# A change to a kernel

A Trainium2 kernel in raw Bass for eight cores. Each change is traced through the code before it is run; then its result is given, and at the end why.

## The inputs

From the reference program:

~~~python
kernel_name = 'mk_flamingo_gated_d2_seqx_r8_7cd373'
~~~

The reference program's inputs, by name, type and shape, before any split over the cores:

~~~text
x: float32 [4, 256, 256]
ctx_512: float32 [4, 256, 64]
g_xattn: float32 [2]
g_ffn: float32 [2]
L0_xattn_q_norm_w: float32 [256]
L0_xattn_k_norm_w: float32 [64]
L0_xattn_w_out: float32 [256, 256]
L0_ffn_w1: float32 [1024, 256]
L0_ffn_b1: float32 [1024]
L0_ffn_w2: float32 [256, 1024]
L0_ffn_b2: float32 [256]
L1_xattn_Wq: float32 [2048, 256]
L1_xattn_w_kc_q: float32 [16, 128, 192]
L1_xattn_w_kc_kv: float32 [16, 128, 64]
L1_xattn_W_qr: float32 [16, 192, 64]
L1_xattn_W_kr: float32 [16, 64, 64]
L1_xattn_Wo: float32 [256, 2048]
L1_ffn_router_w: float32 [64, 256]
L1_ffn_gate_up_proj: float32 [64, 128, 256]
L1_ffn_down_proj: float32 [64, 256, 64]
L1_ffn_shared_gate_w: float32 [64, 256]
L1_ffn_shared_up_w: float32 [64, 256]
L1_ffn_shared_down_w: float32 [256, 64]
L1_ffn_shared_expert_gate_w: float32 [1, 256]
~~~

## The kernel

This version passes the check below. Parts that the changes do not touch are left out, as marked.

~~~python
from contextlib import ExitStack
import numpy as np
import concourse.bass as bass
from concourse import mybir
ALU = mybir.AluOpType
ACT = mybir.ActivationFunctionType
AX = mybir.AxisListType
F32 = mybir.dt.float32
F32R = mybir.dt.float32r
BF16 = mybir.dt.bfloat16
P = 128
CORES = 8
SEQS, T, D = 4, 256, 256
HALVES = T // P
DC = 64
KD = D // P
KT = T // P
EPS = 1e-5
TINY = 1e-5
NEG = -1e30
ROUND = 12582912.0
QH, HD, GROUPS = 16, 16, 4
SETS = QH // GROUPS
STRIP = 2 * HD
HID = 1024
HK = HID // P
HALF = HID // 2
LH, LK, LQ, LR = 16, 128, 192, 64
HP = LH // 2
FCH = 2 * LQ // P
LHALF = LQ // 2
LREST = LHALF - DC
KEYW = 2 * P
# ... lines 34 to 39 left out
GW = KD * 2 * QI
# ... lines 41 to 53 left out
def offsets(table):
    at, out = 0, {}
# ... lines 56 to 61 left out
    own = [np.concatenate([lo[j, :DC], hi[j, :DC]]) for j in range(2)]
    return np.stack([*own, np.concatenate([lo[0, DC:], lo[1, DC:], hi[0, DC:], hi[1, DC:]])])
def shape_constants(half):
# ... lines 65 to 69 left out
        (at, w), into = (tabs[name], c) if name in tabs else (ropes[name], rope)
# ... lines 71 to 84 left out
    scale = f32(HD ** -0.5)
# ... lines 86 to 93 left out
    cos, sin = np.cos(aq), np.sin(aq)
    cross = np.concatenate([sin[:, LHALF:], -sin[:, :LHALF]], -1)
    for name, a in (("cosq", cos), ("sinq", cross)):
# ... lines 97 to 104 stand in the diff
           ("values", 4), ("output", 3), ("turned", 6), ("values", 5), ("output", 4), ("turned", 7), ("values", 6),
           ("output", 5), ("values", 7), ("output", 6), ("output", 7))
ACT_LAST = (("split", 8), ("reduced", 7), ("scores", 6), ("values", 3), ("scores", 7), ("split", 9), ("values", 4),
            ("values", 5), ("values", 6), ("values", 7))
POOL_LAST = (("scaled", 5), ("low", 7), ("scaled", 6), ("scaled", 7), ("low", 8), ("low", 9))
DVE_LAST = (("turned", 4), ("scores", 6), ("scores", 7), ("sums", 6), ("turned", 5), ("sums", 7), ("turned", 6), ("turned", 7))
LAST = HP + 1
# ... lines 112 to 122 stand in the diff
def folds_by(dve, end):
    return sum((n in FOLD_BY_DVE) == dve for n in range(end))
def last_fold_in(bank, end=FOLDS):
# ... lines 126 to 138 left out
def at_step(i, stage):
    p = i - LAG[stage]
    return (p,) if 0 <= p < HP else ()
def in_order(stages, i):
    return [(stage, p) for stage in stages for p in at_step(i, stage)]
class OwnSteps:
    def __init__(self, eng, sem):
        self.eng, self.sem, self.n = eng, sem, 0
# ... lines 147 to 150 left out
def flamingo_core(nc, x, keys_in, queries_in, consts, params, wout, w1, w2, fold_w, query_w, shared, experts, out):
# ... lines 152 to 158 left out
    with ExitStack() as stack:
        def sb(name, shape, dt=F32):
            return stack.enter_context(nc.sbuf_tensor(name, shape, dt))
        def sem(name):
            return stack.enter_context(nc.semaphore(name))
        pair_bank = [stack.enter_context(nc.psum_tensor(f"pair_bank{i}", [P, 2, 512], F32)) for i in range(4)]
        bank = [pair_bank[i // 2][:, i % 2, :] for i in range(8)]
        with ExitStack() as room:
            def rsb(name, shape, dt=F32):
                return room.enter_context(nc.sbuf_tensor(name, shape, dt))
            w_raw, ternary = rsb("w_raw", [P, 2, KD * HID]), rsb("ternary", [P, 2 * KD * HID], BF16)
            fold_raw, query_raw = rsb("fold_raw", [P, FOLD_QUADS * QW]), rsb("query_raw", [P, HP * QRW])
            own_quads = rsb("own_quads", [P, OWN_QUADS * QW])
            qk_room, mout = rsb("qk_room", [P, 3 * GW]), rsb("mout", [P, HP, D])
            qk = qk_room[:, 0:HP * KEYW].rearrange("p (h c) -> p h c", h=HP)
# ... lines 174 to 177 left out
        x_sb, kin, qin = sb("x_sb", [P, D]), sb("kin", [P, KINW]), sb("qin", [P, QINW])
        ctx_sb = kin[:, 0:KT * DC].rearrange("p (i d) -> p i d", d=DC)
        c_sb, par = sb("c_sb", [P, CONSTW]), sb("par", [P, PARW])
        tg = sb("tg", [P, 4])
        stats, mv = sb("stats", [P, 6]), sb("mv", [P, 2])
        var_eps, rstd, minus_rstd, x_sum, sq_sum = (sb(n, [P, 1]) for n in ("var_eps", "rstd", "minus_rstd", "x_sum", "sq_sum"))
        minus_half, squares = sb("minus_half", [P, 1]), sb("squares", [P, D])
        xn = sb("xn", [P, D])
        filler = sb("filler", [P, 2 * T], BF16)
        ones = sb("ones", [P, P])
        table_warm = sb("table_warm", [P, 8])
        def const(name):
            at, w = tabs[name]
            return c_sb[:, at:at + w]
        def param(name):
            for table, room in ((pars, par), (kins, kin), (qins, qin)):
                if name in table:
                    at, w = table[name]
                    return room[:, at:at + w]
        ident = const("ident")
# ... lines 198 to 202 left out
        set_probsT = [probsT_all[:, 2 * n:2 * n + 2].rearrange("p s j k t -> p (s j) k t") for n in range(2)]
        negmax = sb("negmax", [P, QH])
        w1q = ternary[:, 0:KD * HID].rearrange("p (k n) -> p k n", k=KD)
# ... lines 206 to 212 stand in the diff
        keys_c = sb("keys_c", [P, T])
        sh_sb = sb("sh_sb", [P, SHW])
        def lat(p, name):
            room, table, width = (fold_raw, fws, FW) if name in fws else (query_raw, qws, QRW)
            at, w = table[name]
# ... lines 218 to 220 left out
        def quad_place(q, part):
            for *room, count in quad_rooms:
                if q < count:
                    return room[part][:, q * QW:(q + 1) * QW]
                q -= count
        def quad(q):
# ... lines 227 to 232 stand in the diff
        with ExitStack() as room:
            def rsb(name, shape, dt=F32):
                return room.enter_context(nc.sbuf_tensor(name, shape, dt))
# ... lines 236 to 240 left out
            masked = [rsb(f"masked{n}", [P, GROUPS, T]) for n in range(2)]
            v_strips, one_strips = rsb("v_strips", [P, KT, 2, GROUPS, STRIP]), rsb("one_strips", [P, 2, STRIP])
            psum_inv = rsb("psum_inv", [P, P])
# ... lines 244 to 250 stand in the diff
            h_rnd = pre
            hmax2 = rsb("hmax2", [P, 2])
            hstep, hscale, hdeq = (rsb(n, [P, 1]) for n in ("hstep", "hscale", "hdeq"))
            hqT = rsb("hqT", [P, 2, HALF], BF16)
        with ExitStack() as room:
            hT = rsb("hT", [P, KD, P])
# ... lines 257 to 281 left out
        def across(a, n):
            return a.unsqueeze(1).broadcast_to([P, n, a.shape[-1]])
        x_in, kin_in, qin_in, ident_in, causal_in, par_in, c2_in = (
            sem(n) for n in ("x_in", "kin_in", "qin_in", "ident_in", "causal_in", "par_in", "c2_in"))
        w1_in, w2_in, wout_in, sh_in, stored = (sem(n) for n in ("w1_in", "w2_in", "wout_in", "sh_in", "stored"))
        fold_in, query_in = ([sem(f"{n}_in{p}") for p in range(HP)] for n in ("fold", "query"))
        e_in = [sem(f"e_in{q}") for q in range(QUADS)]
        dve_own, pool_own, act_own = sem("dve_own"), sem("pool_own"), sem("act_own")
        ones_ready, tg_ready = sem("ones_ready"), sem("tg_ready")
        k_var, k_root, a_var, a_root, strips_zero, v_ready = (
            sem(n) for n in ("k_var", "k_root", "a_var", "a_root", "strips_zero", "v_ready"))
        kr_ready, q_ready, kT_ready, keysT_sb, qT_ready, qT_sb_dve, qT_sb_act = (
            sem(n) for n in ("kr_ready", "q_ready", "kT_ready", "keysT_sb", "qT_ready", "qT_sb_dve", "qT_sb_act"))
        scores_ready, negmax_ready, exp_done, pT_ready, pT_sb_dve, pT_sb_act, sums_ready, pv_done = (
            sem(n) for n in ("scores_ready", "negmax_ready", "exp_done", "pT_ready", "pT_sb_dve", "pT_sb_act", "sums_ready",
                             "pv_done"))
        oT_sb, wout_done, x1_done = (sem(n) for n in ("oT_sb", "wout_done", "x1_done"))
# ... lines 299 to 312 stand in the diff
            sem(n) for n in ("ls_ready", "lneg_ready", "lexp_done", "linv_ready", "lscaled", "lpT_ready", "lpT_sb", "lpv_done"))
        ctxT_sb, lout_done = sem("ctxT_sb"), sem("lout_done")
        d_var, d_root, xd_ready, hTd_ready, hTd_dve, hTd_act = (
            sem(n) for n in ("d_var", "d_root", "xd_ready", "hTd_ready", "hTd_dve", "hTd_act"))
        logits_ready, rmax_ready, rexp_done, sgate_done = (
            sem(n) for n in ("logits_ready", "rmax_ready", "rexp_done", "sgate_done"))
        gate_ready, silu_done, act_ready, actT_ready, actT_sb, down_done, x4_done = (
            sem(n) for n in ("gate_ready", "silu_done", "act_ready", "actT_ready", "actT_sb", "down_done", "x4_done"))
        e_hi_ready, e_lo_pool, e_lo_dve, hT_hi_ready, hT_lo_ready = (
            sem(n) for n in ("e_hi_ready", "e_lo_pool", "e_lo_dve", "hT_hi_ready", "hT_lo_ready"))
        block = stack.enter_context(nc.Block())
        @block.sync
        def _(sp):
# ... lines 326 to 331 left out
            sp.dma_start(w_raw[:, 0], w1).then_inc(w1_in, 16)
            sp.dma_start(w_raw[:, 1], w2).then_inc(w2_in, 16)
            sp.dma_start(wout_sb[:], wout).then_inc(wout_in, 16)
            for p in range(1, 4):
                fold_weights(p)
            sp.dma_start(par[:], params).then_inc(par_in, 16)
            for p in range(4, HP):
                fold_weights(p)
            sp.dma_start(c_sb[:, CONSTS_EARLY:], consts[:, CONSTS_EARLY:]).then_inc(c2_in, 16)
            for p in range(HP):
                sp.dma_start(query_raw[:, p * QRW:(p + 1) * QRW], query_w[p]).then_inc(query_in[p], 16)
            sp.dma_start(sh_sb[:], shared).then_inc(sh_in, 16)
            raw = range(OWN_QUADS, OWN_QUADS + RAW_QUADS)
            for q in range(QUADS):
                if q in raw:
                    sp.wait_ge(wq_ready, 2)
                elif raw.stop <= q < raw.stop + FOLD_QUADS:
                    sp.wait_ge(folded, len(FOLD_KINDS) * min(((q - raw.stop + 1) * QW - 1) // FW + 1, HP))
                elif q >= raw.stop + FOLD_QUADS:
                    sp.wait_ge(lq_ready, ((q - raw.stop - FOLD_QUADS + 1) * QW - 1) // QRW + 1)
                sp.dma_start(quad(q), experts[q]).then_inc(e_in[q], 16)
            sp.wait_ge(x4_done, 1)
            sp.dma_start(out, x_sb[:]).then_inc(stored, 16)
            sp.wait_ge(stored, 16)
        @block.gpsimd
        def _(g):
            own = OwnSteps(g, pool_own)
            nc.gpsimd.memset(filler[:], 1.0).then_inc(ones_ready, 1)
            nc.gpsimd.memset(ones[:], 1.0).then_inc(ones_ready, 1)
# ... lines 361 to 385 left out
            for n in range(2):
                nc.gpsimd.tensor_copy(v_strips[:, :, n, :, n * HD:(n + 1) * HD], ctx_sb.rearrange("p i (g d) -> p i g d", d=HD)
# ... lines 388 to 397 stand in the diff
            g.wait_ge(w_scale_ready, 2)
            nc.gpsimd.tensor_scalar(w_raw[:, 1], w_raw[:, 1], w_scale[:, 1:2], ROUND, ALU.mult, ALU.add).then_inc(w_rounded, 1)
            g.wait_ge(x1_done, 1)
            nc.gpsimd.tensor_tensor(x_biased[:], x_sb[:], b2_gain[:], ALU.add).then_inc(x_biased_ready, 1)
            g.wait_ge(c2_in, 16)
            half = DC // 2
            cosk = const("cosk").rearrange("p (i d) -> p i d", d=DC)
            sink = const("sink").rearrange("p (i d) -> p i d", d=DC)
            for lo, other in ((0, half), (half, 0)):
                nc.gpsimd.tensor_tensor(kvtmp[:, :, lo:lo + half], ctx_sb[:, :, other:other + half],
                                        sink[:, :, lo:lo + half], ALU.mult)
# ... lines 409 to 419 stand in the diff
                    split_low(nc.gpsimd, n // 2, c * CHUNK, (c + 1) * CHUNK).then_inc(e_lo_pool, 1)
            def add_turned(p):
                if p < HP - 1:
# ... lines 423 to 443 left out
        def root(act, var_ready, root_ready):
            act.wait_ge(var_ready, 1)
            nc.scalar.activation(rstd[:], var_eps[:], ACT.Sqrt).then_inc(root_ready, 1)
        warmed = []
        def warm(func):
            n = len(warmed)
            warmed.append(func)
            nc.scalar.activation(table_warm[:, n:n + 1], ones[:, 0:1], func)
# ... lines 452 to 464 left out
        def _(act):
# ... lines 466 to 476 left out
            def copy_folds(point):
                for n in folds_at(point, False):
                    act.wait_ge(folded, n + 1)
                    home, src = fold_home(n)
                    nc.scalar.copy(home, src).then_inc(fold_act, 1)
# ... lines 482 to 484 left out
            nc.scalar.copy(qT[:, 2:4].rearrange("p s t -> p (s t)"), bank[6][:, 0:2 * P]).then_inc(qT_sb_act, 1)
            def exps(s):
                if s >= 2:
                    act.wait_ge(pT_ready, 2 * (s - 1))
                for g in range(GROUPS):
                    at = GROUPS * s + g
                    act.wait_ge(negmax_ready, at + 1)
                    nc.scalar.activation(set_probs[s % 2][:, g], masked[s % 2][:, g], ACT.Exp, bias=negmax[:, at:at + 1],
                                         scale=-1.0).then_inc(exp_done, 1)
            def evacuate_pT(s):
                act.wait_ge(pT_ready, 2 * s + 2)
                if s >= 2:
                    act.wait_ge(pv_done, s - 1)
# ... lines 498 to 507 stand in the diff
                    exps(s)
                if s == 0:
                    copy_folds("scores")
# ... lines 511 to 515 left out
            copy_folds("attn")
            def signs(n, rounded, lo, hi):
# ... lines 518 to 544 stand in the diff
                act.wait_ge(lneg_ready, p + 1)
                if p >= 4:
                    act.wait_ge(lpT_ready, p - 3)
                for j in range(2):
                    h = 2 * p + j
                    last = nc.scalar.activation(probs[p % 4][:, j], pair_bank[scores_pair(p)][:, j, 0:T], ACT.Exp, bias=lneg[:, h:h + 1],
                                                accum_out=lsum[:, h:h + 1])
# ... lines 552 to 562 left out
            def evacuate_ctx(p):
# ... lines 564 to 566 left out
                nc.scalar.copy(ctxT[p % 2][:], bank[values_bank(p)][:, 0:P]).then_inc(ctxT_sb, 1)
            def split_high(q, half):
                act.wait_ge(e_in[q], 16)
                if 5 <= q < 7:
                    act.wait_ge(qr_ready, HP)
                if 7 <= q < HI_SLOTS:
                    act.wait_ge(lout_done, HP)
                if q >= HI_SLOTS:
                    act.wait_ge(gate_ready, q - HI_SLOTS + 2)
                cols = slice(half * GW // 2, (half + 1) * GW // 2)
                nc.scalar.copy(quad_hi(q)[:, cols], quad(q)[:, cols]).then_inc(e_hi_ready, 1)
            stages_act = {"heads": evacuate_heads, "scores": exps_c, "values": evacuate_ctx, "reduced": evacuate_q}
# ... lines 579 to 586 stand in the diff
            nc.scalar.activation(squares[:], xn[:], ACT.Square, accum_out=sq_sum[:]).then_inc(d_var, 1)
            act.wait_ge(hTd_ready, 2)
            nc.scalar.copy(hT[:, 1], bank[4][:, 0:P]).then_inc(hTd_act, 1)
            act.wait_ge(hTd_dve, 1)
            act.wait_ge(hTd_act, 1)
            nc.scalar.copy(hT_hi[:].rearrange("p k t -> p (k t)"), hT[:].rearrange("p k t -> p (k t)")).then_inc(hT_hi_ready, 1)
            act.wait_ge(rmax_ready, 1)
            nc.scalar.activation(rexp[:], bank[6][:, 0:E], ACT.Exp, bias=rmax[:, 0:1], scale=rstd[:]).then_inc(rexp_done, 1)
            act.wait_ge(d_root, 2)
            nc.scalar.activation(sgate[:], bank[6][:, E:RW], ACT.Exp, scale=minus_rstd[:]).then_inc(sgate_done, 1)
# ... lines 597 to 626 left out
        def _(pe):
# ... lines 628 to 638 left out
            def copied_out(b, end=FOLDS):
                n = last_fold_in(b, end)
                if n is not None:
                    copy_done(n)
            def copy_done(n):
                by_dve = n in FOLD_BY_DVE
                pe.wait_ge(fold_dve if by_dve else fold_act, folds_by(by_dve, n + 1))
            def folds(point):
# ... lines 647 to 663 stand in the diff
                for _ in range(count):
                    nc.tensor.matmul(free_bank, filler[:, 0:P], filler[:], start=True, stop=True)
# ... lines 666 to 679 left out
            def scores(s):
# ... lines 681 to 690 left out
            def turn_probs(s, half):
                if s >= 1:
                    pe.wait_ge((pT_sb_dve, pT_sb_act)[half], s)
                dst = bank[4 + half].rearrange("p (j k t) -> p j k t", j=2, k=KT)
# ... lines 695 to 700 left out
            def sums_or_values(s, part):
                c, n = divmod(s, 2)
                if s == 0:
                    pe.wait_ge(v_ready, 4)
                    copied_out(6, FOLDED["scores"])
                if s == 2:
                    pe.wait_ge(negmax_ready, QH)
                pe.wait_ge(pT_sb_dve, s + 1)
                pe.wait_ge(pT_sb_act, s + 1)
                for k in range(KT):
                    for g in range(GROUPS):
                        stationary = one_strips[:, n] if part == 0 else v_strips[:, k, n, g]
                        last = nc.tensor.matmul((sums_place, nums_place)[part](c)[strip(g)], stationary,
                                                set_probsT[n][:, g, k], start=n == 0 and k == 0 and (part == 0 or c == 1),
                                                stop=(n == 1 and k == KT - 1), skip_group_check=True)
                if part == 1:
                    last.then_inc(pv_done, 1)
                elif n == 1:
                    last.then_inc(sums_ready, 1)
            def values(s):
                for part in range(2):
                    sums_or_values(s, part)
            scores(0)
            folds("scores")
            keep_clock(WARM["scores"], bank[5])
# ... lines 726 to 750 stand in the diff
                last = nc.tensor.matmul(bank[1][:, 0:D], oT[:, k], wout_sb[:, k], start=(k == 0), stop=(k == KD - 1))
                if k == 0:
# ... lines 753 to 812 stand in the diff
                wq = lat(p, "wq").rearrange("p (k j l) -> p k j l", k=KD, j=2)
                for j in range(2):
                    for dk in range(KD):
# ... lines 816 to 818 left out
            def queries(p):
                pe.wait_ge(heads_sb, p + 1)
                before = last_user(query_bank, p)
# ... lines 822 to 828 stand in the diff
                for c in range(4):
                    rows = slice(c * LREST, (c + 1) * LREST)
                    last = nc.tensor.matmul(dst[rows, 2 * P:3 * P], w[:, 2 * P + c * LREST:2 * P + (c + 1) * LREST], q[:, c % 2],
                                            start=True, stop=True)
                last.then_inc(lq_ready, 1)
            def reduced(p):
# ... lines 835 to 839 left out
                dst = bank[reduced_bank(p)]
# ... lines 841 to 849 left out
            def scores_c(p):
                if p == 0:
                    copied_out(0)
                    copied_out(1)
                    pe.wait_ge(keys_c_sb, 1)
                pe.wait_ge(q_pair_sb, p + 1)
                if p == HP - 1:
                    pe.wait_ge(heads_sb, HP)
# ... lines 858 to 862 left out
                last.then_inc(ls_ready, 1)
            def turn_probs_c(p):
# ... lines 865 to 870 stand in the diff
                        last = nc.tensor.transpose(dst[:, j, k], probs[p % 4][:, j, k * P:(k + 1) * P], ident)
                last.then_inc(lpT_ready, 1)
            def values_c(p):
# ... lines 874 to 876 left out
                elif p == HP - 1:
                    pe.wait_ge(q_pair_sb, HP)
# ... lines 879 to 885 left out
            def output(p):
# ... lines 887 to 890 left out
                nc.tensor.matmul(bank[3][:, 0:D], ctxT[p % 2][:], mout[:, p], start=(p == 0), stop=(p == HP - 1)
                                 ).then_inc(lout_done, 1)
# ... lines 893 to 900 stand in the diff
            pe.wait_ge(xd_ready, 1)
            for k in range(KD):
                nc.tensor.transpose(bank[5 - k][:, 0:P], xn[:, k * P:(k + 1) * P], ident).then_inc(hTd_ready, 1)
# ... lines 904 to 906 left out
            router = sha("router").rearrange("p (k e) -> p k e", k=KD)
# ... lines 908 to 934 left out
            def turn_act(n):
                pe.wait_ge(act_ready, n + 1)
                dst = bank[4 + n % 2]
# ... lines 938 to 945 left out
            def down(n):
# ... lines 947 to 951 left out
                for c in range(2):
                    at = GW + c * D
# ... lines 954 to 968 left out
        def statistics(own, var_ready):
            own(nc.vector.bn_stats(stats[:], x_sb[:]))
            own(nc.vector.bn_aggr(mv[:], stats[:]))
            nc.vector.tensor_scalar(var_eps[:], mv[:, 1:2], EPS, None, ALU.add).then_inc(var_ready, 1)
        def normalised(own, dve, root_ready, done):
            dve.wait_ge(root_ready, 1)
            own(nc.vector.reciprocal(rstd[:], rstd[:]))
            nc.vector.tensor_scalar(xn[:], x_sb[:], mv[:, 0:1], rstd[:], ALU.subtract, ALU.mult).then_inc(done, 1)
        @block.vector
        def _(dve):
# ... lines 979 to 1006 left out
            def maxima(s):
# ... lines 1008 to 1012 left out
                for g in range(GROUPS):
                    at = GROUPS * s + g
# ... lines 1015 to 1021 left out
            def normalise_sets(c):
# ... lines 1023 to 1027 left out
                nc.vector.tensor_tensor(oT[:, c], nums_place(c), psum_inv[:], ALU.mult).then_inc(oT_sb, 1)
            def copy_folds(point):
                for n in folds_at(point, True):
# ... lines 1031 to 1040 stand in the diff
                nc.vector.reciprocal(w_scale[:, n:n + 1], w_mean[:, n:n + 1]).then_inc(w_scale_ready, 1)
            maxima(0)
            copy_folds("scores")
            for s in range(SETS):
# ... lines 1045 to 1077 stand in the diff
                nc.vector.scalar_tensor_tensor(out=pre[:, n], in0=bank[n], scalar=adeq[:],
                                               in1=param("b1")[:, n * HALF:(n + 1) * HALF],
                                               op0=ALU.mult, op1=ALU.add).then_inc(pre_ready, 1)
# ... lines 1081 to 1083 left out
            dve.wait_ge(gelu_done, 2)
            own(nc.vector.tensor_reduce(hmax2[:, 1:2], hid[:, 1], AX.X, ALU.max, apply_absolute_value=True))
            own(nc.vector.tensor_scalar(hstep[:], hmax2[:, 1:2], hmax2[:, 0:1], 1.0 / 127.0, ALU.max, ALU.mult))
# ... lines 1087 to 1109 stand in the diff
                    dve.wait_ge(roped, p - 1)
                    dve.wait_ge(qr_ready, p - 1)
                src = bank[query_bank(p)][:, 0:FCH * P].rearrange("p (f t) -> p f t", f=FCH)
# ... lines 1113 to 1116 left out
                nc.vector.tensor_tensor(partner[low], src[high], sinq[high], ALU.mult).then_inc(lq_turned, 1)
                if p == HP - 1:
                    dve.wait_ge(lq_turned, HP)
                    nc.vector.tensor_tensor(mine[:], mine[:], partner[:], ALU.add).then_inc(last_roped, 1)
# ... lines 1121 to 1185 left out
def laid_out(f):
# ... lines 1187 to 1213 left out
    router = np.concatenate([f["L1_ffn_router_w"], f["L1_ffn_shared_expert_gate_w"]], 0)
# ... lines 1215 to 1227 left out
    queries, kw = rows(f["g_xattn"], f["g_ffn"], f["L0_xattn_q_norm_w"]), rows(f["L0_xattn_k_norm_w"])
# ... lines 1229 to 1245 left out
~~~

## The check

Each version is built for the chip and then run in the instruction-level simulator with its race detector on. The run must end, and the outputs must be finite and agree with the reference within bounds. A version can fail by a data race, a semaphore race, a deadlock, NaN or inf, wrong values, a read of memory that it has not written, or a refusal by the build. The simulator fills memory that was never written with NaN and refuses most reads of bytes that still belong to an earlier tile.

## Change 1, to the kernel above

~~~diff
--- before.py
+++ after.py
@@ -97,8 +97,8 @@
         put(name, pair_order(np.stack([a.T, a.T])).transpose(1, 0, 2))
     return c, rope
 LAG = {"heads": 0, "split": 1, "queries": 1, "reduced": 2, "scores": 3, "sums": 3, "scaled": 4, "turned": 5, "values": 6, "output": 7}
-PE_ORDER = ("heads", "turned", "scores", "queries", "output", "values", "reduced")
-ACT_ORDER = ("heads", "split", "scores", "values", "reduced")
+PE_ORDER = ("heads", "turned", "scores", "queries", "folds", "output", "values", "reduced")
+ACT_ORDER = ("heads", "folds", "split", "scores", "values", "reduced")
 POOL_ORDER = ("scaled", "queries")
 DVE_ORDER = ("turned", "scores", "queries", "sums")
 PE_LAST = (("turned", 4), ("scores", 6), ("reduced", 7), ("values", 3), ("scores", 7), ("output", 2), ("turned", 5),
@@ -112,11 +112,12 @@
 SPLIT_AT = {q - 1: q for q in range(AHEAD, QUADS)}
 FOLD_KINDS = ("keys", "output")
 FOLDS = HP * len(FOLD_KINDS)
-FOLDED = {"scores": 2, "attn": 3, "norm": 7, "h1": 12, "turned": 13, "y": 16}
+FOLDED = {"scores": 2, "attn": 3, "norm": 6, "aT": 7, "h1": 11, "y": 13, "step 2": 15, "step 3": 16}
 POINTS = list(FOLDED)
-FOLD_BANK = (7, 6, 7, 3, 4, 5, 7, 6, 3, 7, 0, 1, 6, 3, 0, 6)
-FOLD_BY_DVE = (0, 5, 6, 9, 10, 11, 15)
-WARM = {"start": 18, "scores": 1, "attn": 1, "norm": 1, "gelu": 2, "y": 1, "router": 3}
+FOLD_BANK = (7, 6, 7, 3, 4, 5, 7, 6, 3, 7, 2, 0, 3, 0, 1, 4)
+FOLD_BY_DVE = (0, 12)
+TURNED_BANK = (4, 5, 0, 1)
+WARM = {"start": 18, "scores": 1, "attn": 0, "norm": 0, "gelu": 3, "y": 0, "router": 3}
 def folds_before(point):
     n = POINTS.index(point)
     return FOLDED[POINTS[n - 1]] if n else 0
@@ -206,7 +207,8 @@
         w2q = ternary[:, KD * HID:].rearrange("p (k n) -> p k n", k=HK)
         w_abs = sb("w_abs", [P, 4])
         w_mean, w_scale = sb("w_mean", [P, 2]), sb("w_scale", [P, 2])
-        unround = sb("unround", [P, 1])
+        unround, rounding = sb("unround", [P, 1]), sb("rounding", [P, 1])
+        spread = sb("spread", [P, P])
         w2_gain, b2_gain = sb("w2_gain", [P, 1]), sb("b2_gain", [P, D])
         kvtmp = sb("kvtmp", [P, KT, DC])
         kv_r = sb("kv_r", [P, KT, 2 * DC])
@@ -227,6 +229,8 @@
             return quad_place(q, 0)
         def quad_lo(q):
             return quad_place(q, 1)
+        def spare_columns(n):
+            return mout[:, n:n + 2].rearrange("p h c -> p (h c)")
         def sha(name):
             at, w = shas[name]
             return sh_sb[:, at:at + w]
@@ -244,7 +248,7 @@
             oT = rsb("oT", [P, KD, P])
             wout_sb = rsb("wout_sb", [P, KD, D])
         with ExitStack() as room:
-            maxc, guard, step, ascale, adeq = (rsb(n, [P, 1]) for n in ("maxc", "guard", "step", "ascale", "adeq"))
+            maxc, step, ascale, adeq = (rsb(n, [P, 1]) for n in ("maxc", "step", "ascale", "adeq"))
             x_biased, a_rnd = rsb("x_biased", [P, D]), rsb("a_rnd", [P, D])
             aT = rsb("aT", [P, KD, P], BF16)
             pre, hid = rsb("pre", [P, 2, HALF]), rsb("hid", [P, 2, HALF])
@@ -299,14 +303,16 @@
         w_abs_act, w_abs_dve, w_sum_ready, w_scale_ready, w_rounded, unround_ready, wq_ready, x_biased_ready = (
             sem(n) for n in ("w_abs_act", "w_abs_dve", "w_sum_ready", "w_scale_ready", "w_rounded", "unround_ready", "wq_ready",
                              "x_biased_ready"))
-        b_var, b_root, a_rnd_ready, aT_ready, aT_sb = (
-            sem(n) for n in ("b_var", "b_root", "a_rnd_ready", "aT_ready", "aT_sb"))
+        xb_ready, b_var, b_root, a_rnd_ready, aT_ready, aT_sb = (
+            sem(n) for n in ("xb_ready", "b_var", "b_root", "a_rnd_ready", "aT_ready", "aT_sb"))
+        w_folded = sem("w_folded")
         h1_ready, pre_ready, gelu_done, h_rnd_ready, hT_turned, hqT_dve, hqT_act, y_ready, x2_done = (
             sem(n) for n in ("h1_ready", "pre_ready", "gelu_done", "h_rnd_ready", "hT_turned", "hqT_dve", "hqT_act",
                              "y_ready", "x2_done"))
         kv_ready, kvT_ready, keys_c_sb = (sem(n) for n in ("kv_ready", "kvT_ready", "keys_c_sb"))
         folded, fold_act, fold_dve = sem("folded"), sem("fold_act"), sem("fold_dve")
-        c_var, c_root, xc_ready, hT_ready, hT_sb = (sem(n) for n in ("c_var", "c_root", "xc_ready", "hT_ready", "hT_sb"))
+        c_var, xc_ready, hT_ready, hT_dve, hT_act, spread_ready, deviations, tables_ready = (
+            sem(n) for n in ("c_var", "xc_ready", "hT_ready", "hT_dve", "hT_act", "spread_ready", "deviations", "tables_ready"))
         heads_ready, heads_sb, lq_ready, lq_turned, roped, last_roped, qr_ready, q_pair_sb = (
             sem(n) for n in ("heads_ready", "heads_sb", "lq_ready", "lq_turned", "roped", "last_roped", "qr_ready", "q_pair_sb"))
         ls_ready, lneg_ready, lexp_done, linv_ready, lscaled, lpT_ready, lpT_sb, lpv_done = (
@@ -388,10 +394,33 @@
                                       ).then_inc(v_ready, 1)
                 nc.gpsimd.memset(one_strips[:, n, n * HD:(n + 1) * HD], 1.0).then_inc(v_ready, 1)
             nc.gpsimd.memset(unround[:], -ROUND).then_inc(unround_ready, 1)
+            nc.gpsimd.memset(rounding[:], ROUND).then_inc(unround_ready, 1)
+            def half_absolutes(dst, raw, spare):
+                own(nc.gpsimd.tensor_scalar(dst, raw, 0.0, -NEG, ALU.max, ALU.min))
+                own(nc.gpsimd.tensor_scalar(spare, raw, 0.5, 1.0, ALU.mult, ALU.mult))
+                own(nc.gpsimd.tensor_tensor(dst, dst, spare, ALU.subtract))
+            def fold_half(columns):
+                w = columns.shape[-1] // 2
+                return nc.gpsimd.tensor_tensor(columns[:, 0:w], columns[:, 0:w], columns[:, w:], ALU.add)
+            def inverse_deviation(sum_ready, root_ready):
+                g.wait_ge(sum_ready, 1)
+                own(nc.gpsimd.tensor_scalar(var_eps[:], sq_sum[:], 1.0 / D, D * D * EPS, ALU.mult, ALU.add))
+                last = nc.gpsimd.tensor_tensor(rstd[:], var_eps[:], minus_half[:], ALU.pow)
+                last.then_inc(root_ready, 1)
+            q = HID // 2
+            g.wait_ge(w1_in, 16)
+            half_absolutes(spare_columns(4), w_raw[:, 0, 2 * q:3 * q], spare_columns(6))
+            half_absolutes(spare_columns(6), w_raw[:, 0, 3 * q:4 * q], spare_columns(2))
+            own(nc.gpsimd.tensor_tensor(spare_columns(4), spare_columns(4), spare_columns(6), ALU.add))
+            fold_half(spare_columns(4)).then_inc(w_folded, 1)
+            g.wait_ge(w2_in, 16)
+            half_absolutes(spare_columns(6), w_raw[:, 1, 3 * q:4 * q], spare_columns(2))
+            fold_half(spare_columns(6)).then_inc(w_folded, 1)
             g.wait_ge(w_scale_ready, 1)
             for n in range(KD):
                 cols = w_raw[:, 0, n * HID:(n + 1) * HID]
                 nc.gpsimd.tensor_scalar(cols, cols, w_scale[:, 0:1], ROUND, ALU.mult, ALU.add).then_inc(w_rounded, 1)
+            inverse_deviation(b_var, b_root)
             g.wait_ge(par_in, 16)
             g.wait_ge(tg_ready, 1)
             own(nc.gpsimd.tensor_tensor(b2_gain[:], param("b2"), tg[:, 2:3].broadcast_to([P, D]), ALU.mult))
@@ -409,11 +438,10 @@
             own(nc.gpsimd.tensor_tensor(kv_r[:, :, 0:DC], ctx_sb, cosk, ALU.mult))
             own(nc.gpsimd.tensor_tensor(kv_r[:, :, 0:DC], kv_r[:, :, 0:DC], kvtmp[:], ALU.add))
             nc.gpsimd.tensor_copy(kv_r[:, :, DC:2 * DC], kv_r[:, :, 0:DC]).then_inc(kv_ready, 1)
-            def inverse_deviation(sum_ready, root_ready):
-                g.wait_ge(sum_ready, 1)
-                own(nc.gpsimd.tensor_scalar(var_eps[:], sq_sum[:], 1.0 / D, D * D * EPS, ALU.mult, ALU.add))
-                last = nc.gpsimd.tensor_tensor(rstd[:], var_eps[:], minus_half[:], ALU.pow)
-                last.then_inc(root_ready, 1)
+            g.wait_ge(c_var, 1)
+            own(nc.gpsimd.tensor_scalar(var_eps[:], sq_sum[:], 1.0 / D, D * D * EPS, ALU.mult, ALU.add))
+            own(nc.gpsimd.tensor_tensor(rstd[:], var_eps[:], minus_half[:], ALU.pow))
+            nc.gpsimd.tensor_scalar(spread[:], ident, rstd[:], 0.0, ALU.mult, ALU.add).then_inc(spread_ready, 1)
             def low_of_half(n):
                 g.wait_ge(e_hi_ready, n + 1)
                 for c in range(2 * (n % 2), 2 * (n % 2) + 2):
@@ -498,10 +526,12 @@
                 nc.scalar.copy(set_probsT[s % 2][:, 2:4].rearrange("p g k t -> p (g k t)"), bank[5]).then_inc(pT_sb_act, 1)
             def absolutes(n):
                 act.wait_ge(w1_in, 16)
-                spare = qk[:, HP // 2:].rearrange("p h c -> p (h c)")[:, 0:HID]
+                cols = (HID, 3 * HID // 2)[n]
+                spare = qk[:, 2:].rearrange("p h c -> p (h c)")[:, 0:cols]
                 if n > 0:
+                    act.wait_ge(w2_in, 16)
                     act.wait_ge(w_abs_act, n)
-                nc.scalar.activation(spare, w_raw[:, 0, n * HID:(n + 1) * HID], ACT.Abs, accum_out=w_abs[:, n:n + 1]
+                nc.scalar.activation(spare, w_raw[:, n, 0:cols], ACT.Abs, accum_out=w_abs[:, 2 * n:2 * n + 1]
                                      ).then_inc(w_abs_act, 1)
             for s in range(SETS + 1):
                 if s < SETS:
@@ -518,27 +548,31 @@
                 act.wait_ge(w_rounded, rounded)
                 return nc.scalar.activation(ternary[:, n * KD * HID + lo:n * KD * HID + hi], w_raw[:, n, lo:hi], ACT.Sign,
                                             bias=unround[:])
-            act.wait_ge(unround_ready, 1)
-            signs(0, 1, 0, HID)
+            warm(ACT.Gelu)
+            def squared(ready, done):
+                act.wait_ge(ready, 1)
+                nc.scalar.activation(squares[:], xn[:], ACT.Square, accum_out=sq_sum[:]).then_inc(done, 1)
+            act.wait_ge(unround_ready, 2)
+            signs(0, 1, 0, HID).then_inc(wq_ready, 1)
+            squared(xb_ready, b_var)
             signs(0, 2, HID, KD * HID).then_inc(wq_ready, 1)
-            warm(ACT.Sqrt)
-            act.wait_ge(b_var, 1)
-            nc.scalar.activation(guard[:], var_eps[:], ACT.Sqrt, scale=(TINY / 127.0) ** 2)
-            root(act, b_var, b_root)
+            act.wait_ge(w_abs_act, 2)
             copy_folds("norm")
-            warm(ACT.Gelu)
+            copy_folds("aT")
             for n in range(2):
                 act.wait_ge(pre_ready, n + 1)
                 nc.scalar.activation(hid[:, n], pre[:, n], ACT.Gelu).then_inc(gelu_done, 1)
+            signs(1, KD + 1, 0, KD * HID).then_inc(wq_ready, 1)
             copy_folds("h1")
-            signs(1, KD + 1, 0, KD * HID).then_inc(wq_ready, 1)
-            act.wait_ge(hT_turned, 2)
-            nc.scalar.activation(hqT[:, 1], bank[5], ACT.Copy, bias=-ROUND).then_inc(hqT_act, 1)
-            warm(ACT.Sqrt)
-            copy_folds("turned")
+            for n in range(2):
+                act.wait_ge(hT_turned, 2 * n + 2)
+                nc.scalar.activation(hqT[:, n, D:2 * D], bank[TURNED_BANK[2 * n + 1]][:, 0:D], ACT.Copy, bias=-ROUND
+                                     ).then_inc(hqT_act, 1)
             act.wait_ge(kvT_ready, 1)
-            nc.scalar.copy(keys_c[:], bank[5][:, 0:T]).then_inc(keys_c_sb, 1)
-            root(act, c_var, c_root)
+            nc.scalar.copy(keys_c[:], bank[1][:, 0:T]).then_inc(keys_c_sb, 1)
+            squared(xc_ready, c_var)
+            act.wait_ge(hT_ready, 2)
+            nc.scalar.copy(hT[:, 1], bank[5][:, 0:P]).then_inc(hT_act, 1)
             copy_folds("y")
             warm(ACT.Exp)
             def exps_c(p):
@@ -579,8 +613,12 @@
             stages_act["split"] = lambda n: split_high(*divmod(n, 2))
             for i in range(LAST):
                 for stage in ACT_ORDER:
-                    for p in at_step(i, stage):
-                        stages_act[stage](p)
+                    if stage == "folds":
+                        if f"step {i}" in FOLDED:
+                            copy_folds(f"step {i}")
+                    else:
+                        for p in at_step(i, stage):
+                            stages_act[stage](p)
             for stage, p in ACT_LAST:
                 stages_act[stage](p)
             act.wait_ge(xd_ready, 1)
@@ -647,17 +685,23 @@
                 for n in range(folds_before(point), FOLDED[point]):
                     p, kind = n // len(FOLD_KINDS), FOLD_KINDS[n % len(FOLD_KINDS)]
                     pe.wait_ge(fold_in[p], 16)
-                    if FOLD_BANK[n] in (2, 3):
-                        pe.wait_ge(negmax_ready, QH)
+                    if FOLD_BANK[n] == 3:
+                        pe.wait_ge(oT_sb, KD)
                     if FOLD_BANK[n] == 6 and point == "scores":
                         pe.wait_ge(qT_sb_act, 1)
                     elif FOLD_BANK[n] == 6:
                         pe.wait_ge(aT_sb, 1)
-                    if FOLD_BANK[n] in (4, 5):
+                    if FOLD_BANK[n] in (4, 5) and point == "norm":
                         pe.wait_ge(pT_sb_dve, SETS)
                         pe.wait_ge(pT_sb_act, SETS)
-                    if FOLD_BANK[n] in (0, 1):
-                        pe.wait_ge(pre_ready, 2)
+                    elif FOLD_BANK[n] == 4:
+                        pe.wait_ge(tables_ready, 1)
+                    if FOLD_BANK[n] == 0:
+                        pe.wait_ge(hqT_dve, 2)
+                    if FOLD_BANK[n] == 1:
+                        pe.wait_ge(keys_c_sb, 1)
+                    if FOLD_BANK[n] == 2:
+                        pe.wait_ge(w_scale_ready, 2)
                     copied_out(FOLD_BANK[n], n)
                     {"keys": fold_keys, "output": fold_output}[kind](p, fold_home(n)[1]).then_inc(folded, 1)
             def keep_clock(count, free_bank):
@@ -726,25 +770,30 @@
             scores(1)
             def weight_sum(n):
                 pe.wait_ge(ones_ready, 2)
-                pe.wait_ge((w_abs_act, w_abs_dve)[n], 2)
-                if n == 1:
+                pe.wait_ge(w_abs_act, n + 1)
+                pe.wait_ge(w_abs_dve, n + 1)
+                if n == 0:
+                    pe.wait_ge(negmax_ready, QH)
+                else:
                     pe.wait_ge(w_scale_ready, 1)
-                for half in range(2):
-                    at = 2 * n + half
-                    last = nc.tensor.matmul(bank[2][:, n:n + 1], ones[:], w_abs[:, at:at + 1], start=(half == 0), stop=(half == 1))
+                for i, at in enumerate((2 * n, 2 * n + 1, 2 * n + 1)):
+                    last = nc.tensor.matmul(bank[2][:, n:n + 1], ones[:], w_abs[:, at:at + 1], start=(i == 0), stop=(i == 2))
                 last.then_inc(w_sum_ready, 1)
             for s in range(SETS + 1):
                 if s < SETS:
                     turn_probs(s, 0)
                     turn_probs(s, 1)
+                if s == 1:
+                    sums_or_values(0, 0)
                 if s + 2 < SETS:
                     scores(s + 2)
-                if 1 <= s < SETS - 1:
-                    values(s - 1)
-            for part in range(2):
-                for s in (SETS - 2, SETS - 1):
-                    sums_or_values(s, part)
+                if s == 1:
+                    sums_or_values(0, 1)
+                if s == 2:
+                    values(1)
+            values(2)
             weight_sum(0)
+            values(3)
             pe.wait_ge(wout_in, 16)
             for k in range(KD):
                 pe.wait_ge(oT_sb, k + 1)
@@ -753,60 +802,65 @@
                     folds("attn")
                     keep_clock(WARM["attn"], bank[5])
             last.then_inc(wout_done, 1)
-            weight_sum(1)
             folds("norm")
-            pe.wait_ge(oT_sb, 2)
-            keep_clock(WARM["norm"], bank[0])
             pe.wait_ge(a_rnd_ready, 1)
             for k in range(KD):
                 last = nc.tensor.transpose(bank[6][:, k * P:(k + 1) * P], a_rnd[:, k * P:(k + 1) * P], ident)
             last.then_inc(aT_ready, 1)
+            weight_sum(1)
+            folds("aT")
             pe.wait_ge(aT_sb, 1)
-            for n in range(2):
-                if n == 0:
-                    pe.wait_ge(wq_ready, 1)
-                for k in range(KD):
+            pe.wait_ge(x1_done, 1)
+            for k in range(KD):
+                pe.wait_ge(wq_ready, k + 1)
+                for n in range(2):
                     last = nc.tensor.matmul(bank[n], aT[:, k], w1q[:, k, n * HALF:(n + 1) * HALF],
                                             start=(k == 0), stop=(k == KD - 1))
-                last.then_inc(h1_ready, 1)
+                    if k == KD - 1:
+                        last.then_inc(h1_ready, 1)
             folds("h1")
-            keep_clock(WARM["gelu"], bank[2])
+            pe.wait_ge(pre_ready, 2)
+            keep_clock(WARM["gelu"], bank[0])
             for bank_next in (4, 5):
-                copied_out(bank_next)
-            for n in range(2):
+                copied_out(bank_next, FOLDED["h1"])
+            pe.wait_ge(pre_ready, 2)
+            for quarter in range(4):
+                n, at = divmod(quarter, 2)
                 pe.wait_ge(h_rnd_ready, n + 1)
-                for c in range(HK // 2):
-                    last = nc.tensor.transpose(bank[4 + n][:, c * P:(c + 1) * P], h_rnd[:, n, c * P:(c + 1) * P], ident)
+                for c in range(2):
+                    cols = slice((2 * at + c) * P, (2 * at + c + 1) * P)
+                    last = nc.tensor.transpose(bank[TURNED_BANK[quarter]][:, c * P:(c + 1) * P], h_rnd[:, n, cols], ident)
                 last.then_inc(hT_turned, 1)
-            folds("turned")
-            pe.wait_ge(wq_ready, 2)
-            pe.wait_ge(hqT_dve, 1)
+            pe.wait_ge(wq_ready, KD + 1)
+            copied_out(2, FOLDED["h1"])
             for c in range(HK):
+                if c % 2 == 0:
+                    quarter = c // 2
+                    pe.wait_ge((hqT_dve, hqT_act)[quarter % 2], quarter // 2 + 1)
                 n, at = c // (HK // 2), c % (HK // 2) * P
-                if c == HK // 2:
-                    pe.wait_ge(hqT_act, 1)
                 last = nc.tensor.matmul(bank[2][:, 0:D], hqT[:, n, at:at + P], w2q[:, c],
                                         start=(c == 0), stop=(c == HK - 1))
             last.then_inc(y_ready, 1)
             pe.wait_ge(kv_ready, 1)
             for i in range(KT):
-                last = nc.tensor.transpose(bank[5][:, i * P:(i + 1) * P], kv_r[:, i, 0:2 * DC], ident)
+                last = nc.tensor.transpose(bank[1][:, i * P:(i + 1) * P], kv_r[:, i, 0:2 * DC], ident)
             last.then_inc(kvT_ready, 1)
             folds("y")
-            copied_out(7)
-            keep_clock(WARM["y"], bank[7])
             pe.wait_ge(xc_ready, 1)
-            pe.wait_ge(hqT_dve, 1)
             for k in range(KD):
-                last = nc.tensor.transpose(bank[4][:, k * P:(k + 1) * P], xn[:, k * P:(k + 1) * P], ident)
-            last.then_inc(hT_ready, 1)
+                nc.tensor.transpose(bank[4 + k][:, 0:P], xn[:, k * P:(k + 1) * P], ident).then_inc(hT_ready, 1)
+            def spread_deviations():
+                pe.wait_ge(spread_ready, 1)
+                nc.tensor.matmul(bank[4][:, 0:P], ones[:], spread[:], start=True, stop=True).then_inc(deviations, 1)
             def heads(p):
                 pe.wait_ge(query_in[p], 16)
                 if p == 0:
-                    pe.wait_ge(hT_sb, 1)
+                    pe.wait_ge(hT_dve, 1)
+                    pe.wait_ge(hT_act, 1)
+                    copied_out(7, FOLDED["y"])
                 else:
                     if p == 1:
-                        copied_out(3)
+                        copied_out(3, FOLDED["y"])
                     before = last_user(heads_bank, p)
                     if before is not None:
                         pe.wait_ge(heads_sb, before + 1)
@@ -822,7 +876,9 @@
                 if before is not None:
                     pe.wait_ge(lq_turned, before + 1)
                 elif p == 1:
-                    pe.wait_ge(keys_c_sb, 1)
+                    pe.wait_ge(hT_act, 1)
+                else:
+                    pe.wait_ge(xc_ready, 1)
                 w, q, dst = lat(p, "wkcq"), q_heads[p % 2], bank[query_bank(p)]
                 for j in range(2):
                     nc.tensor.matmul(dst[:, j * P:(j + 1) * P], w[:, j * P:(j + 1) * P], q[:, j], start=True, stop=True)
@@ -865,6 +921,8 @@
                 pe.wait_ge(lscaled, p + 1)
                 if p >= 1:
                     pe.wait_ge(lpT_sb, p)
+                else:
+                    copied_out(4)
                 dst = bank[4].rearrange("p (j k t) -> p j k t", j=2, k=KT)
                 for j in range(2):
                     for k in range(KT):
@@ -893,8 +951,15 @@
             stages = {"heads": heads, "queries": queries, "reduced": reduced, "scores": scores_c, "turned": turn_probs_c,
                       "values": values_c, "output": output}
             for i in range(LAST):
-                for stage, p in in_order(PE_ORDER, i):
-                    stages[stage](p)
+                for stage in PE_ORDER:
+                    if stage == "folds":
+                        if f"step {i}" in FOLDED:
+                            folds(f"step {i}")
+                        if i == 0:
+                            spread_deviations()
+                    else:
+                        for p in at_step(i, stage):
+                            stages[stage](p)
             for stage, p in PE_LAST:
                 stages[stage](p)
             keep_clock(WARM["router"], bank[0])
@@ -1031,10 +1096,10 @@
                     dve.wait_ge(folded, n + 1)
                     home, src = fold_home(n)
                     nc.vector.tensor_copy(home, src).then_inc(fold_dve, 1)
-            def w2_absolutes(n):
-                dve.wait_ge(w2_in, 16)
-                nc.vector.tensor_reduce(w_abs[:, 2 + n:3 + n], w_raw[:, 1, n * HID:(n + 1) * HID], AX.X, ALU.add,
-                                        apply_absolute_value=True).then_inc(w_abs_dve, 1)
+            def sum_absolutes(n):
+                dve.wait_ge(w_folded, n + 1)
+                nc.vector.tensor_reduce(w_abs[:, 2 * n + 1:2 * n + 2], spare_columns((4, 6)[n])[:, 0:D], AX.X, ALU.add
+                                        ).then_inc(w_abs_dve, 1)
             def weight_scale(n):
                 dve.wait_ge(w_sum_ready, n + 1)
                 own(nc.vector.tensor_scalar(w_mean[:, n:n + 1], bank[2][:, n:n + 1], 1.0 / (D * HID), TINY, ALU.mult, ALU.max))
@@ -1045,33 +1110,34 @@
                 if s + 1 < SETS:
                     maxima(s + 1)
                 if s == SETS - 1:
+                    sum_absolutes(0)
                     normalise_sets(0)
                 evacuate_pT(s)
-                if s == SETS - 2:
-                    w2_absolutes(0)
+            weight_scale(0)
             normalise_sets(1)
-            weight_scale(0)
-            w2_absolutes(1)
             dve.wait_ge(wout_done, 1)
             nc.vector.scalar_tensor_tensor(out=x_sb[:], in0=bank[1][:, 0:D], scalar=tg[:, 0:1], in1=x_sb[:],
-                                           op0=ALU.mult, op1=ALU.add).then_inc(x1_done, 1)
+                                           op0=ALU.mult, op1=ALU.add, accum_out=x_sum[:]).then_inc(x1_done, 1)
             dve.wait_ge(x1_done, 1)
-            statistics(own, b_var)
-            own(nc.vector.tensor_scalar(xn[:], x_sb[:], mv[:, 0:1], None, ALU.subtract))
+            def centred(done):
+                nc.vector.scalar_tensor_tensor(out=xn[:], in0=x_sb[:], scalar=float(D), in1=x_sum[:].broadcast_to([P, D]),
+                                               op0=ALU.mult, op1=ALU.subtract).then_inc(done, 1)
+            centred(xb_ready)
+            dve.wait_ge(xb_ready, 1)
             own(nc.vector.tensor_reduce(maxc[:], xn[:], AX.X, ALU.max, apply_absolute_value=True))
-            dve.wait_ge(b_root, 1)
-            own(nc.vector.tensor_scalar(step[:], maxc[:], 1.0 / 127.0, guard[:], ALU.mult, ALU.max))
-            nc.vector.reciprocal(rstd[:], rstd[:])
+            own(nc.vector.tensor_scalar(step[:], maxc[:], 1.0 / 127.0, D * TINY * EPS ** 0.5 / 127.0, ALU.mult, ALU.max))
             own(nc.vector.reciprocal(ascale[:], step[:]))
-            nc.vector.tensor_scalar(a_rnd[:], xn[:], ascale[:], ROUND, ALU.mult, ALU.add).then_inc(a_rnd_ready, 1)
-            own(nc.vector.tensor_scalar(adeq[:], step[:], rstd[:], w_mean[:, 0:1], ALU.mult, ALU.mult))
-            weight_scale(1)
-            dve.wait_ge(tg_ready, 1)
-            own(nc.vector.tensor_scalar(w2_gain[:], w_mean[:, 1:2], tg[:, 2:3], None, ALU.mult))
+            dve.wait_ge(unround_ready, 2)
+            nc.vector.scalar_tensor_tensor(out=a_rnd[:], in0=xn[:], scalar=ascale[:], in1=rounding[:].broadcast_to([P, D]),
+                                           op0=ALU.mult, op1=ALU.add).then_inc(a_rnd_ready, 1)
+            sum_absolutes(1)
             dve.wait_ge(aT_ready, 1)
             nc.vector.tensor_scalar(aT[:].rearrange("p k t -> p (k t)"), bank[6][:, 0:D], -ROUND, None, ALU.add
                                     ).then_inc(aT_sb, 1)
-            copy_folds("norm")
+            weight_scale(1)
+            dve.wait_ge(tg_ready, 1)
+            dve.wait_ge(b_root, 1)
+            own(nc.vector.tensor_scalar(adeq[:], step[:], rstd[:], w_mean[:, 0:1], ALU.mult, ALU.mult))
             dve.wait_ge(par_in, 16)
             for n in range(2):
                 dve.wait_ge(h1_ready, n + 1)
@@ -1087,23 +1153,28 @@
             own(nc.vector.reciprocal(hscale[:], hstep[:]))
             for n in range(2):
                 nc.vector.tensor_scalar(h_rnd[:, n], hid[:, n], hscale[:], ROUND, ALU.mult, ALU.add).then_inc(h_rnd_ready, 1)
+            for n in range(2):
+                dve.wait_ge(hT_turned, 2 * n + 1)
+                nc.vector.tensor_scalar(hqT[:, n, 0:D], bank[TURNED_BANK[2 * n]][:, 0:D], -ROUND, None, ALU.add).then_inc(hqT_dve, 1)
+            own(nc.vector.tensor_scalar(w2_gain[:], w_mean[:, 1:2], tg[:, 2:3], None, ALU.mult))
             own(nc.vector.tensor_scalar(hdeq[:], hstep[:], w2_gain[:], None, ALU.mult))
-            dve.wait_ge(hT_turned, 1)
-            nc.vector.tensor_scalar(hqT[:, 0], bank[4], -ROUND, None, ALU.add).then_inc(hqT_dve, 1)
-            copy_folds("h1")
-            copy_folds("turned")
             dve.wait_ge(y_ready, 1)
             dve.wait_ge(x_biased_ready, 1)
             own(nc.vector.scalar_tensor_tensor(out=x_sb[:], in0=bank[2][:, 0:D], scalar=hdeq[:], in1=x_biased[:],
-                                               op0=ALU.mult, op1=ALU.add))
-            statistics(own, c_var)
-            normalised(own, dve, c_root, xc_ready)
+                                               op0=ALU.mult, op1=ALU.add, accum_out=x_sum[:]))
+            centred(xc_ready)
             dve.wait_ge(hT_ready, 1)
-            nc.vector.tensor_copy(hT[:].rearrange("p k t -> p (k t)"), bank[4][:, 0:D]).then_inc(hT_sb, 1)
+            nc.vector.tensor_copy(hT[:, 0], bank[4][:, 0:P]).then_inc(hT_dve, 1)
             copy_folds("y")
             cosq = const("cosq").rearrange("p (f t) -> p f t", f=FCH)
             sinq = const("sinq").rearrange("p (f t) -> p f t", f=FCH)
             dve.wait_ge(c2_in, 16)
+            dve.wait_ge(deviations, 1)
+            for name in ("cosq", "sinq"):
+                table = const(name).rearrange("p (f t) -> p f t", f=FCH)
+                last = nc.vector.tensor_tensor(table, table, across(bank[4][:, 0:P], FCH), ALU.mult)
+            last.then_inc(tables_ready, 1)
+            dve.wait_ge(tables_ready, 1)
             def turn(p):
                 dve.wait_ge(lq_ready, p + 1)
                 if p >= 2:
~~~

### Trace

1. The hunks, in order.
 - Tables: PE_ORDER and ACT_ORDER gain "folds". FOLDED, FOLD_BANK, FOLD_BY_DVE and WARM change, and TURNED_BANK is new.
 - SBUF: `rounding`, `spread` and `spare_columns(n)` (a view of `mout`) are new; `guard` goes.
 - Semaphores: `xb_ready`, `w_folded`, `hT_dve`, `hT_act`, `spread_ready`, `deviations` and `tables_ready` are new; `c_root` and `hT_sb` go.
 - Pool: half-absolutes of parts of `w_raw` into `mout[:, 2:8]`, `inverse_deviation(b_var, b_root)`, and `spread`.
 - ACT: `absolutes` covers both weights. The signs of w1 now increment `wq_ready` twice, and Square replaces Sqrt.
 - PE: new order for sums, values, weight sums, h1, transposes and folds, with new bank waits.
 - DVE: `sum_absolutes`, `centred`, earlier `weight_scale(0)`, split hqT copies, and scaled cosq/sinq tables.

2. Fold copies. DVE owns folds 0 and 12.
 - DVE calls that remain are "scores" (n = 0, 1), "y" (n = 11, 12), and any in left-out lines. Fold 0 and fold 12 are both served.
 - ACT calls are scores (1), attn (2), norm (3, 4, 5), aT (6), h1 (7 to 10), y (11), step 2 (13, 14) and step 3 (15). All 16 are copied, each under `folded >= n + 1`.
 - On PE, `scores_c(0)` runs at step 3 and waits for folds 13 and 14, which PE issues at step 2 and ACT copies at step 2. That is no cycle.

3. Weight absolutes: do the columns cover the weights?
 - w1 has 2048 columns. ACT takes 0:1024. Pool takes 1024:1536 and 1536:2048 as relu(x) - x/2 = |x|/2, adds them, and folds 512 columns to 256.
 - DVE sums 256 columns into `w_abs[:, 1]`, and the matmul list `(2 * n, 2 * n + 1, 2 * n + 1)` counts that column twice. The total is right.
 - w2: ACT takes 0:1536, Pool takes 1536:2048. Right again.

4. Scratch overlap.
 - ACT's spare is `qk[:, 2:]`, 6 * 256 = 1536 columns, which fits. ACT waits `w_abs_act >= 2` before `copy_folds("norm")`, whose fold 4 would be keys of p = 2.
 - Pool's spare is `mout[:, 2:4]`, where fold 5 should land (`fold_home` is left out). Pool's last use of it closes through `own` before the first `w_rounded`, and ACT waits `w_rounded >= 1` before the norm folds. That orders the two.

5. Does DVE's early `weight_scale(0)` deadlock?
 - It needs `w_sum_ready >= 1`, given by PE's `weight_sum(0)` after `values(2)`.
 - That needs `w_abs_dve >= 1`, which DVE gives at s = 3 before `evacuate_pT(3)`, and `w_abs_act >= 1` from ACT.
 - `values(2)` needs `pT_sb_dve >= 3`, already given. None of these needs `normalise_sets(1)`, so no cycle appears.

6. `weight_sum(0)` now sets `start` in bank 2 between values(2) and values(3). Could bank 2 hold the open c = 1 sums?
 - `sums_place` and `nums_place` are left out. The passing order issued `weight_sum(0)` with no `oT_sb` wait while DVE could still be reading the c = 1 places, which points away from bank 2.
 - The new part order also needs sums(1) and nums(1) in different banks, since `part == 0 or c == 1` starts both. The printed lines do not settle this.

7. `wq_ready` changed meaning, so each waiter is counted.
 - Before: `signs(0, 1, 0, HID)` had no increment. `signs(0, 2, HID, KD * HID)` made it 1, and `signs(1, KD + 1, 0, KD * HID)` made it 2. Value 2 meant that both halves of `w_raw` had been read.
 - After: `signs(0, 1, 0, HID).then_inc(wq_ready, 1)` makes 1, the second w1 call makes 2, and the w2 call makes 3.
 - PE follows the change: `pe.wait_ge(wq_ready, k + 1)` waits for 1 and 2, and `pe.wait_ge(wq_ready, KD + 1)` waits for 3 before `w2q`.
 - The sync engine keeps `if q in raw: sp.wait_ge(wq_ready, 2)`, and no hunk touches it. Value 2 is now reached with w2 not yet read.

8. What does that wait protect?
 - Quads q in OWN_QUADS .. OWN_QUADS + RAW_QUADS - 1 are called `raw`, and `sp.dma_start(quad(q), experts[q])` writes them after it. The `quad_rooms` lines are left out, but a wait on both sign passes makes `w_raw` the room.
 - Their extent is also unseen. The old threshold of 2, reached only by the w2 pass, fits a room that reaches `w_raw[:, 1]`.
 - Tracing the sync queue: q below OWN_QUADS has no wait besides queue order, and the first raw q waits for 2. Later raw quads wait for the same value, so nothing else holds them.

9. Accesses to `w_raw[:, 1]` still open when `wq_ready` is 2:
 - ACT's `signs(1, KD + 1, ...)` comes after the norm and aT folds and both Gelus.
 - Pool's `tensor_scalar(w_raw[:, 1], w_raw[:, 1], w_scale[:, 1:2], ...)` waits `w_scale_ready >= 2`. That follows PE's `weight_sum(1)` and DVE's `weight_scale(1)`.
 - Does value 2 imply either? ACT's second w1 call waits `w_rounded >= 2` and follows `xb_ready`. Neither depends on `w_scale_ready >= 2`, so both accesses are unordered with the DMA.
 - The Trainium skill's page "DMA: Bandwidth & Descriptors" says, of a DMA that depends on an earlier one, that the ordering an author has is the completion semaphore. No semaphore wait here runs from the w2 sign pass to the DMA.

10. Remaining places, briefly.
 - Bank 0 for quarter 2 is written after `pre_ready >= 2`; fold 11 into bank 0 waits `hqT_dve >= 2`.
 - Bank 1 is reused for kv after all hqT waits; fold 14 waits `keys_c_sb`.
 - Bank 2 fold 10 waits `w_scale_ready >= 2`, and y waits for its copy.
 - Bank 4 passes from xn transpose (`hT_dve`) to spread matmul to tables (`tables_ready`) to fold 15 to `copied_out(4)` in `turn_probs_c(0)`. It is closed.
 - `spread` is written by Pool before `spread_ready`, and all Pool operands are in SBUF.

11. Weighing. Steps 2 to 5 and 10 close, and step 6 rests on unseen places. Steps 7 to 9 leave a real hole: a threshold of 2 kept while the count grew to 3. The expert DMA into the raw-weight room is unordered with Pool's rounding and ACT's sign read of w2. The forecast is a data race on `w_raw`, reported ahead of any wrong w2 value it would cause.

Verdict before the run: it fails with a data race (chance of passing: 6 in 100).

### Result

The version failed with a data race.

~~~text
RaceCondition: Single-core race (core 0)
READ(w_raw) without proper synchronization with prior op WRITE(w_raw) that updates e_in5 to 16, but this READ only waited on e_in5 >= 0. The prior op is SDMA packets on HWDGE queue of SP (qSPDynamicHW) engines 0,1,2,3,4,5,6,7,8,9,10,11,12,13,14,15 (#30 on engine 0).
Prior Instruction I-84 :  SP DMACopy wait:S[wq_ready]>=2 out=[dt.float32@w_raw_set+1536:[[4096, 128], [1, 1536]]] in=[dt.float32@experts_set+983040:[[1536, 128], [1, 1536]]] queue=qSPDynamicHW mode=Copy oob_is_err=True cce_op=AluOpType.bypass single_packet=False ant_dge_precooked=True  update:S[e_in5]+=16
Current Instruction I-176 :  PL TensorScalarPtr wait:S[w_scale_ready]>=2 out=[dt.float32@w_raw_set+2048:[[4096, 128], [1, 2048]]] in=[dt.float32@w_raw_set+2048:[[4096, 128], [1, 2048]], dt.float32@w_scale_set+1:[[2, 128], [1, 1]], 12582912] op0=AluOpType.mult reverse0=False op1=AluOpType.add reverse1=False apply_transpose=False is_tensor_scalar_addr=False is_scalar_tensor_tensor=False is_tensor_tensor_scan=False negate_second_output=False  update:S[w_rounded]++1
~~~

## Trying a fix

Steps 7 to 9 found this fault. I-84, the quad 5 DMA, waits `wq_ready` >= 2 and writes columns 1536 to 3071 of `w_raw`; I-176, Pool's rounding, reads from column 2048. The SP wait must count the third increment, from the w2 signs: `KD + 1`.

~~~diff
--- before.py
+++ after.py
@@ -351,5 +351,5 @@
             for q in range(QUADS):
                 if q in raw:
-                    sp.wait_ge(wq_ready, 2)
+                    sp.wait_ge(wq_ready, KD + 1)
                 elif raw.stop <= q < raw.stop + FOLD_QUADS:
                     sp.wait_ge(folded, len(FOLD_KINDS) * min(((q - raw.stop + 1) * QW - 1) // FW + 1, HP))
~~~

The third `wq_ready` increment comes from ACT's w2 sign pass, which waits for Pool's last `w_rounded`, so both accesses precede every raw quad's DMA. The w2 signs need no expert quad in the printed lines, so no cycle should arise. The remaining risk is a second fault in left-out places, above all the banks of step 6 or the homes of the folds. The printed orders look closed, which favours a pass. Chance of passing: 84 in 100.

The patched version passed the check.

The pass confirms that waiting for the third increment closes the reported race and that no further fault shows in the simulator; the patched version was not run on a chip. It cures the fault and keeps the change. Given up is the earlier start of raw quads that hold only w1 columns, likely quad 4, which wait for the w2 pass as before the change. The other printed waits on `wq_ready`, PE's, already match the new count.

## Why change 1 failed

The deciding rule comes from the code: unless the last use of the bytes is already ordered before the write in another way, the threshold must count an increment that follows that use. Before the change, the second increment was itself the w2 sign pass, which follows Pool's rounding, so the kept wait covered both.

A chip would likely be harmed (not run): expert data could replace w2, or Pool could rewrite expert data.

The trace in hindsight. The forecast was right, by the right cause. Steps 7 to 9 decided it.

Step 8 inferred the room and its extent without the left-out `quad_rooms` lines, and the message confirms both for the quad that it names. Step 6 left the places of `sums_place` and `nums_place` open, and step 4 guessed where `fold_home` puts fold 5. The patched version keeps those lines and passes, so neither hides a fault that the simulator's check reports; the pass does not show the places themselves.

To carry over. When a change adds increments to a semaphore, list every waiter on it in all engine blocks, untouched ones included, and recount which increment now satisfies each threshold and which buffer uses that leaves open.
